# Splitting the second layer's projection by graph on the tensor engine and moving part of it ahead of the fourth layer's transposes

A Trainium2 kernel in raw Bass, reviewed for correctness before it was run.

## The reference

~~~python
import numpy as np
import jax
import jax.numpy as jnp
def _softmax(x, axis=-1):
    return jax.nn.softmax(x, axis=axis)
def _gelu(x):
    return jax.nn.gelu(x, approximate=True)
def _silu(x):
    return jax.nn.silu(x)
def _sigmoid(x):
    return jax.nn.sigmoid(x)
def _layernorm(x, axis=-1, eps=1e-05):
    m = jnp.mean(x, axis=axis, keepdims=True)
    v = jnp.var(x, axis=axis, keepdims=True)
    return (x - m) / jnp.sqrt(v + eps)
def _scatter_add(tgt, idx, src, axis=0):
    return tgt.at[idx].add(src)
def _segment_sum(src, seg, n):
    return jax.ops.segment_sum(src, seg, n)
kernel_name = 'mk_adj_preln_d4_adj_r2_2029e1'
def setup_inputs(seed: int=0):
    np.random.seed(seed)
    _w = jnp.asarray
    def _rec_inputs():
        import jax
        import jax.numpy as jnp
        _gk = jax.random.key(seed)
        x = -0.0002928 + 1 * jax.random.normal(jax.random.fold_in(_gk, 1), (128, 128, 256), jnp.float32)
        _a = jax.random.bernoulli(jax.random.fold_in(_gk, 2), 0.0625, (128, 128, 128))
        _a = jnp.logical_or(_a, jnp.swapaxes(_a, -1, -2))
        _a = jnp.logical_or(_a, jnp.eye(128, dtype=bool))
        _af = _a.astype(jnp.float32)
        _af = _af * jax.random.uniform(jax.random.fold_in(_gk, 3), (128, 128, 128), jnp.float32, 0.05, 1)
        adj = _af
        _nm = jnp.ones((128, 128), dtype=bool)
        nodemask = _nm
        return (x, adj, nodemask)
    x, adj, nodemask = _rec_inputs()
    def _L0_gnn_setup():
        import jax, jax.numpy as jnp
        import numpy as np
        B, N, DIN, DOUT, K = (4, 1024, 256, 256, 3)
        key = jax.random.key(seed)
        ks = jax.random.split(key, 8)
        X = jax.random.normal(ks[0], (B, N, DIN), dtype=jnp.float32)
        A = jax.random.uniform(ks[1], (B, N, N), dtype=jnp.float32)
        Wv = jax.random.normal(ks[2], (DIN, DOUT), dtype=jnp.float32) * 0.02
        bv = jax.random.normal(ks[3], (DOUT,), dtype=jnp.float32) * 0.02
        aw = jax.random.normal(ks[4], (2 * DOUT, 1), dtype=jnp.float32) * 0.05
        ab = jax.random.normal(ks[5], (1,), dtype=jnp.float32) * 0.05
        Wk = jax.random.normal(ks[6], (K, DIN, DOUT), dtype=jnp.float32) * 0.02
        bk = jax.random.normal(ks[7], (K, DOUT), dtype=jnp.float32) * 0.02
        return {'X': X, 'A': A, 'Wv': Wv, 'bv': bv, 'aw': aw, 'ab': ab, 'Wk': Wk, 'bk': bk}
    _L0_gnn_all = _L0_gnn_setup()
    _L0_gnn_in = {k: v for k, v in _L0_gnn_all.items() if k in ('Wv', 'bv', 'aw', 'ab', 'Wk', 'bk')}
    del _L0_gnn_all
    def _L1_gnn_setup():
        import jax, jax.numpy as jnp
        import numpy as np
        IN_F = 256
        OUT_F = 256
        ALPHA = 0.2
        NEG_INF = -9000000000000000.0
        key = jax.random.key(seed)
        k1, k2, k3, k4 = jax.random.split(key, 4)
        B, S = (8, 1024)
        hidden_state = jax.random.normal(k1, (B, S, IN_F), dtype=jnp.float32)
        adjacent_matrix = jax.random.uniform(k2, (B, S, S), dtype=jnp.float32)
        bound = 1.0 / np.sqrt(IN_F)
        W = jax.random.uniform(k3, (IN_F, OUT_F), dtype=jnp.float32, minval=-bound, maxval=bound)
        a_bound = 1.414 * np.sqrt(6.0 / (2 * OUT_F + 1))
        a = jax.random.uniform(k4, (2 * OUT_F, 1), dtype=jnp.float32, minval=-a_bound, maxval=a_bound)
        return {'hidden_state': hidden_state, 'adjacent_matrix': adjacent_matrix, 'W': W, 'a': a}
    _L1_gnn_all = _L1_gnn_setup()
    _L1_gnn_in = {k: v for k, v in _L1_gnn_all.items() if k in ('W', 'a')}
    del _L1_gnn_all
    def _L2_gnn_setup():
        import jax, jax.numpy as jnp
        import numpy as np
        B, N, F_IN, F_HID, F_OUT = (32, 512, 256, 256, 256)
        def _gcn_layer(x, adj, W, b):
            support = jnp.einsum('bnf,fh->bnh', x, W)
            return jnp.einsum('bnm,bmh->bnh', adj, support) + b
        key = jax.random.key(seed)
        ks = jax.random.split(key, 8)
        def xavier(k, fan_in, fan_out):
            bound = float(np.sqrt(6.0 / (fan_in + fan_out)))
            return jax.random.uniform(k, (fan_in, fan_out), jnp.float32, -bound, bound)
        return {'batch_graph': jax.random.normal(ks[0], (B, N, F_IN), jnp.float32), 'adj': jax.random.uniform(ks[1], (B, N, N), jnp.float32), 'W1': xavier(ks[2], F_IN, F_HID), 'b1': jnp.zeros((F_HID,), jnp.float32), 'W2': xavier(ks[3], F_HID, F_HID), 'b2': jnp.zeros((F_HID,), jnp.float32), 'W3': xavier(ks[4], F_HID, F_OUT), 'b3': jnp.zeros((F_OUT,), jnp.float32)}
    _L2_gnn_all = _L2_gnn_setup()
    _L2_gnn_in = {k: v for k, v in _L2_gnn_all.items() if k in ('W1', 'b1', 'W2', 'b2', 'W3', 'b3')}
    del _L2_gnn_all
    def _L3_gnn_setup():
        import jax, jax.numpy as jnp
        import numpy as np
        HEADS = 8
        DIM_HEAD = 64
        LA = 0.33
        LD = 0.33
        LG = 0.33
        key = jax.random.key(seed)
        ks = jax.random.split(key, 6)
        B, N, D = (4, 512, 256)
        inner = HEADS * DIM_HEAD
        x = jax.random.normal(ks[0], (B, N, D), jnp.float32)
        mask = jax.random.uniform(ks[1], (B, N)) < 0.9
        adjacency_mat = (jax.random.uniform(ks[2], (B, N, N)) < 0.05).astype(jnp.float32)
        distance_mat = jax.random.uniform(ks[3], (B, N, N), jnp.float32) * 5.0
        W_qkv = jax.random.normal(ks[4], (D, inner * 3), jnp.float32) * 0.02
        W_out = jax.random.normal(ks[5], (inner, D), jnp.float32) * 0.02
        b_out = jnp.zeros((D,), jnp.float32)
        return {'x': x, 'mask': mask, 'adjacency_mat': adjacency_mat, 'distance_mat': distance_mat, 'W_qkv': W_qkv, 'W_out': W_out, 'b_out': b_out}
    _L3_gnn_all = _L3_gnn_setup()
    _L3_gnn_in = {k: v for k, v in _L3_gnn_all.items() if k in ('W_qkv', 'W_out', 'b_out')}
    del _L3_gnn_all
    return {'x': x, 'adj': adj, 'nodemask': nodemask, 'L0_gnn_Wv': _L0_gnn_in['Wv'], 'L0_gnn_bv': _L0_gnn_in['bv'], 'L0_gnn_aw': _L0_gnn_in['aw'], 'L0_gnn_ab': _L0_gnn_in['ab'], 'L0_gnn_Wk': _L0_gnn_in['Wk'], 'L0_gnn_bk': _L0_gnn_in['bk'], 'L1_gnn_W': _L1_gnn_in['W'], 'L1_gnn_a': _L1_gnn_in['a'], 'L2_gnn_W1': _L2_gnn_in['W1'], 'L2_gnn_b1': _L2_gnn_in['b1'], 'L2_gnn_W2': _L2_gnn_in['W2'], 'L2_gnn_b2': _L2_gnn_in['b2'], 'L2_gnn_W3': _L2_gnn_in['W3'], 'L2_gnn_b3': _L2_gnn_in['b3'], 'L3_gnn_W_qkv': _L3_gnn_in['W_qkv'], 'L3_gnn_W_out': _L3_gnn_in['W_out'], 'L3_gnn_b_out': _L3_gnn_in['b_out']}
def reference(x, adj, nodemask, L0_gnn_Wv, L0_gnn_bv, L0_gnn_aw, L0_gnn_ab, L0_gnn_Wk, L0_gnn_bk, L1_gnn_W, L1_gnn_a, L2_gnn_W1, L2_gnn_b1, L2_gnn_W2, L2_gnn_b2, L2_gnn_W3, L2_gnn_b3, L3_gnn_W_qkv, L3_gnn_W_out, L3_gnn_b_out):
    import jax
    import jax.numpy as jnp
    def _L0_gnn_ref(X, A, Wv, bv, aw, ab, Wk, bk):
        import jax, jax.numpy as jnp
        import numpy as np
        B, N, DIN, DOUT, K = (4, 1024, 256, 256, 3)
        d = Wv.shape[1]
        Xw = X @ Wv + bv
        sj = Xw @ aw[:d, 0]
        si = Xw @ aw[d:, 0]
        e = jax.nn.leaky_relu(sj[:, None, :] + si[:, :, None] + ab[0], negative_slope=0.2)
        alpha_matrix = A * jnp.exp(e)
        transition = alpha_matrix / (jnp.sum(alpha_matrix, axis=-1, keepdims=True) + 1e-12)
        H = jnp.zeros(X.shape[:-1] + (d,), dtype=X.dtype)
        Xk = X
        for k in range(Wk.shape[0]):
            H = H + Xk @ Wk[k] + bk[k]
            Xk = jnp.einsum('bij,bjd->bid', transition, Xk)
        return jax.nn.relu(H)
    def _L1_gnn_ref(hidden_state, adjacent_matrix, W, a):
        import jax, jax.numpy as jnp
        import numpy as np
        IN_F = 256
        OUT_F = 256
        ALPHA = 0.2
        NEG_INF = -9000000000000000.0
        Wh = jnp.einsum('bsi,io->bso', hidden_state, W)
        Wh1 = Wh @ a[:OUT_F, :]
        Wh2 = Wh @ a[OUT_F:, :]
        e = Wh1 + jnp.swapaxes(Wh2, 1, 2)
        e = jax.nn.leaky_relu(e, negative_slope=ALPHA)
        attention = jnp.where(adjacent_matrix > 0.5, e, NEG_INF)
        attention = jax.nn.softmax(attention, axis=1)
        h_prime = jnp.einsum('bst,bto->bso', attention, Wh)
        return jax.nn.elu(h_prime)
    def _L2_gnn_ref(batch_graph, adj, W1, b1, W2, b2, W3, b3):
        import jax, jax.numpy as jnp
        import numpy as np
        B, N, F_IN, F_HID, F_OUT = (32, 512, 256, 256, 256)
        def _gcn_layer(x, adj, W, b):
            support = jnp.einsum('bnf,fh->bnh', x, W)
            return jnp.einsum('bnm,bmh->bnh', adj, support) + b
        x = jax.nn.relu(_gcn_layer(batch_graph, adj, W1, b1))
        x = jax.nn.relu(_gcn_layer(x, adj, W2, b2))
        out = _gcn_layer(x, adj, W3, b3)
        return out
    def _L3_gnn_ref(x, mask, adjacency_mat, distance_mat, W_qkv, W_out, b_out):
        import jax, jax.numpy as jnp
        import numpy as np
        HEADS = 8
        DIM_HEAD = 64
        LA = 0.33
        LD = 0.33
        LG = 0.33
        B, N, _ = x.shape
        scale = DIM_HEAD ** (-0.5)
        qkv = (x @ W_qkv).reshape(B, N, HEADS, 3, DIM_HEAD)
        q, k, v = (jnp.transpose(qkv[..., i, :], (0, 2, 1, 3)) for i in range(3))
        dots = jnp.einsum('bhid,bhjd->bhij', q, k) * scale
        big = jnp.finfo(dots.dtype).max
        m2 = mask[:, None, :, None] & mask[:, None, None, :]
        dots = jnp.where(m2, dots, -big)
        attn = jax.nn.softmax(dots, axis=-1) * LA
        adj = jnp.where(m2, adjacency_mat[:, None], 0.0)
        dist = jnp.where(m2, distance_mat[:, None], big)
        attn = attn + LG * adj + LD * jnp.exp(-dist)
        out = jnp.einsum('bhij,bhjd->bhid', attn, v)
        out = jnp.transpose(out, (0, 2, 1, 3)).reshape(B, N, HEADS * DIM_HEAD)
        return out @ W_out + b_out
    h = jnp.maximum(_layernorm(x, axis=-1), 0.0)
    x = x + _L0_gnn_ref(h, adj, L0_gnn_Wv, L0_gnn_bv, L0_gnn_aw, L0_gnn_ab, L0_gnn_Wk, L0_gnn_bk)
    h = jnp.maximum(_layernorm(x, axis=-1), 0.0)
    x = x + _L1_gnn_ref(h, adj, L1_gnn_W, L1_gnn_a)
    h = jnp.maximum(_layernorm(x, axis=-1), 0.0)
    x = x + _L2_gnn_ref(h, adj, L2_gnn_W1, L2_gnn_b1, L2_gnn_W2, L2_gnn_b2, L2_gnn_W3, L2_gnn_b3)
    h = jnp.maximum(_layernorm(x, axis=-1), 0.0)
    x = x + _L3_gnn_ref(h, nodemask, adj, adj, L3_gnn_W_qkv, L3_gnn_W_out, L3_gnn_b_out)
    return x
_drawn_inputs = setup_inputs
def setup_inputs(seed=0):
    import zlib
    import numpy as np
    out = dict(_drawn_inputs(seed))
    spreads = {'L2_gnn_b1': (0.0, 0.31),
     'L2_gnn_b2': (0.0, 0.8),
     'L2_gnn_b3': (0.0, 2.0),
     'L3_gnn_b_out': (0.0, 2.0)}
    factors = {'L0_gnn_Wv': 8.0, 'L0_gnn_bv': 64.0, 'L0_gnn_aw': 8.0, 'L1_gnn_a': 6.524}
    for name, (base, spread) in spreads.items():
        noise = np.random.default_rng([zlib.crc32(name.encode()), seed]).standard_normal(out[name].shape)
        drawn = base * np.exp(spread * noise) if base else spread * noise
        out[name] = jnp.asarray(drawn.astype(out[name].dtype))
    for name, factor in factors.items():
        out[name] = (out[name] * factor).astype(out[name].dtype)
    return out
~~~

## The kernel before

This version passed the check below.

Parts that the change does not touch are left out, as marked.

~~~python
import concourse.bass as bass
from concourse import mybir
from contextlib import ExitStack
def build(nc, x, adj, nodemask, l0_wv, l0_bv, l0_aw, l0_ab, l0_wk, l0_bk, l1_w, l1_a,
          l2_w1, l2_b1, l2_w2, l2_b2, l2_w3, l2_b3, l3_wqkv, l3_wout, l3_bout, out):
    fp32 = mybir.dt.float32
    f32r = mybir.dt.float32r
    bf16 = mybir.dt.bfloat16
    ALU = mybir.AluOpType
    ACT = mybir.ActivationFunctionType
    AX = mybir.AxisListType
    GRAPHS, N, D = x.shape
    P = 128
    C = D // P
    G = 2
    PAIRS = GRAPHS // G
    HEADS = 8
    DH = l3_wout.shape[0] // HEADS
    INNER = HEADS * DH
    HP = HEADS // 2
    KHOPS = l0_wk.shape[0]
    EXT = D + 2
    EPS = 1e-5
    ROW_EPS = 1e-12
    SLOPE = 0.2
    NEG_INF = -9e15
    CAP = 3e38
    BIG = 2.0 ** 127
    SCALE = float(DH) ** -0.5
    LA = 0.33
    ctx = ExitStack()
    with ctx:
        def sb(name, shape, dt=fp32):
            return ctx.enter_context(nc.sbuf_tensor(name, shape, dt))
# ... lines 35 to 51 left out
        c0 = sb("c0", [P, 1])
        k_hi = sb("k_hi", [P, C, KHOPS, EXT], f32r)
        k_lo = sb("k_lo", [P, C, KHOPS, EXT], f32r)
        w1_hi = sb("w1_hi", [P, C, EXT], f32r)
        w1_lo = sb("w1_lo", [P, C, EXT], f32r)
        gb1 = sb("gb1", [P, C])
        gb2 = sb("gb2", [P, C])
# ... lines 59 to 92 left out
        h0_lo = sb("h0_lo", [P, C, G, N], f32r)
        h1_hi = sb("h1_hi", [P, C, G, N], f32r)
        h1_lo = sb("h1_lo", [P, C, G, N], f32r)
        h3_hi = sb("h3_hi", [P, C, G, N], f32r)
        h3_lo = sb("h3_lo", [P, C, G, N], f32r)
# ... lines 98 to 108 left out
        trT = sb("trT", [P, G, N])
        s2 = sb("s2", [P, G, EXT])
        s1 = sb("s1", [P, G, D])
        xt = sb("xt", [P, G, D])
# ... lines 113 to 151 left out
        f = ctx.enter_context(nc.psum_tensor("f", [P, 4, 512], fp32))
        s_banks = ctx.enter_context(nc.psum_tensor("s_banks", [P, 4, 512], fp32))
        HALF = HEADS // 2
        BANKS = (2, 3, 0, 1)
        def half(tile, q):
            return tile[:, q // 2, HALF * (q % 2):HALF * (q % 2 + 1)]
        names = """
            w_in w_in2 w_in3 w_hi w_att w_c w_bsum w_split w_split3 pad_set id_zero id_set
            mask_pad expo_set x_in adj_in mask_in out_done T_h0 T_adj xr adjT h0_hi h0_lo E0 S2p si z0 l0 e0
            alpha rsume rinv tr TT trT s2 A0 s1 B0 xt x1 T_h1 h1_hi h1_lo Wh cap E1 wh2 z1 l1 em nmax1 p1 rden1 whs
            Hp mn ex rx x2 h2 adjs x2b ZT MM zt_hi zt_lo Y1 y1_hi y1 y1_lo SA supa Y2 y2_hi y2 y2_lo SB supb OUT
            x3 x3b ed bd bT T_h3 h3_hi h3_lo Q q K k_even k_odd V v mrow PV0 PV1 ot0_hi ot1_hi ot0_lo ot1_lo
            W0 W1 x4_0 x4_1 w_split2""".split()
        sem = {n: ctx.enter_context(nc.semaphore(n)) for n in names}
        for k in range(4):
            for n in ("stats", "mv", "veps", "rstd", "hn", "dots", "nm", "pr", "ri", "pn", "PT", "at"):
                sem[f"{n}{k}"] = ctx.enter_context(nc.semaphore(f"{n}_{k}"))
# ... lines 169 to 315 left out
        def _(act):
# ... lines 317 to 332 left out
            def f_s2(n):
                act.wait_ge(sem["S2p"], n)
                copy(s2[:, :, :], f[:, 2:4, 0:EXT]).then_inc(sem["s2"], 1)
            def f_exp0(n):
                act.wait_ge(sem["l0"], n)
# ... lines 338 to 344 left out
            def f_h1(n):
                act.wait_ge(sem["T_h1"], n)
                act.activation(h1_hi[:, :, :, :], s_banks[:, 2, :], ACT.Relu).then_inc(sem["h1_hi"], 1)
            def f_att1(n):
                act.wait_ge(sem["nmax1"], n)
# ... lines 350 to 463 left out
        def _(dve):
# ... lines 465 to 534 left out
            def f_parts1(n):
                dve.wait_ge(sem["Wh"], n)
                dve.tensor_copy(wh2[:, :, :], f[:, 2:4, D:EXT]).then_inc(sem["wh2"], 1)
            def f_logits1(n):
                dve.wait_ge(sem["E1"], n)
# ... lines 540 to 624 left out
            def turn(fn, f0, f1, s, so, after_h0=None, after_rden=None):
# ... lines 626 to 646 left out
                if f1 is not None:
                    lo_relu(1, s_banks[:, 2, :], h1_hi, h1_lo, f1)
                if s is not None:
                    norm_apply(3, x3, s)
# ... lines 651 to 670 left out
                    f_x2(f1)
                    f_x2_sum(f1)
                    dve.wait_ge(sem["x2"], f1)
                    norm_stats(2, x2, f1)
                if s is not None:
                    s_max(0, s)
                    s_max(1, s)
                if f1 is not None:
                    norm_apply(2, x2, f1)
                if f0 is not None:
                    f_cap(f0)
                if s is not None:
                    s_rsum(0, s)
                if f1 is not None:
                    f_h2(f1)
                if s is not None:
                    s_max(2, s)
                    s_rsum(1, s)
                    s_max(3, s)
                    s_at(0, s)
                    s_rsum(2, s)
                if f1 is not None:
                    f_mask(f1)
                if s is not None:
                    s_at(1, s)
                    s_rsum(3, s)
                if f1 is not None:
                    f_zt_lo(f1)
                if fn is not None:
                    f_norm0(fn)
                if s is not None:
                    s_at(2, s)
                    s_at(3, s)
                    s_ot_lo(0, s)
                if fn is not None:
                    norm_apply(0, x0, fn)
                if f1 is not None:
                    s_y_lo(1, f1)
                if f0 is not None:
                    f_xt(f0)
                    f_x1(f0)
                if s is not None:
                    s_ot_lo(1, s)
            turn(1, None, None, None, None)
            dve.wait_ge(sem["w_in"], 16 * LOADS1)
            wl1 = w_raw[:, :, 3 * D:4 * D]
            k = 0
            for c in range(C):
                for j in range(2):
                    dve.tensor_tensor_reduce(out=products[:, k, :], in0=wv_raw[:, c, :], in1=aw_bc[:, j, :], scale=1.0,
                                             scalar=0.0, op0=ALU.mult, op1=ALU.add, accum_out=att0[:, c, j:j + 1])
                    dve.tensor_tensor_reduce(out=products[:, k + 1, :], in0=wl1[:, c, :], in1=a_bc[:, j, :], scale=1.0,
                                             scalar=0.0, op0=ALU.mult, op1=ALU.add, accum_out=att1[:, c, j:j + 1])
                    k += 2
            for j in range(2):
                last = dve.tensor_tensor_reduce(out=products[:, k + j, :], in0=bv_bc[:, :], in1=aw_bc[:, j, :], scale=1.0,
                                                scalar=0.0, op0=ALU.mult, op1=ALU.add, accum_out=c_part[:, j:j + 1])
            last.then_inc(sem["w_att"], 1)
            dve.wait_ge(sem["w_att"], 1)
            dve.tensor_tensor(c_part[:, 2:3], c_part[:, 0:1], c_part[:, 1:2], ALU.add).then_inc(sem["w_c"], 1)
            dve.tensor_tensor(bsum_a[:, :], bk_bc[:, 0, :], bk_bc[:, 1, :], ALU.add).then_inc(sem["w_bsum"], 1)
            dve.wait_ge(sem["w_c"], 1)
            dve.tensor_tensor(c0[:, :], c_part[:, 2:3], ab_bc[:, :], ALU.add)
            dve.wait_ge(sem["w_bsum"], 1)
            dve.tensor_tensor(bsum[:, :], bsum_a[:, :], bk_bc[:, 2, :], ALU.add)
            cols0 = [(k_hi[:, :, j, 0:D], k_lo[:, :, j, 0:D], w_raw[:, :, j * D:(j + 1) * D]) for j in range(KHOPS)]
            cols1 = [(k_hi[:, :, KHOPS - 1, D + i:D + i + 1], k_lo[:, :, KHOPS - 1, D + i:D + i + 1], att0[:, :, 1 - i:2 - i])
                     for i in range(2)]
            cols2 = [(w1_hi[:, :, 0:D], w1_lo[:, :, 0:D], wl1)]
            cols3 = [(w1_hi[:, :, D + i:D + i + 1], w1_lo[:, :, D + i:D + i + 1], att1[:, :, 1 - i:2 - i]) for i in range(2)]
            parts = cols0 + cols1 + cols2 + cols3
            for hi, lo, full in parts:
                last = hi_part(hi, full)
            last.then_inc(sem["w_hi"], 1)
            dve.wait_ge(sem["w_hi"], 1)
            for hi, lo, full in parts:
                last = lo_part(lo, full, hi)
            last.then_inc(sem["w_split"], 1)
            def split_layer2():
                dve.memset(mrow0[:, :, :], 0.0)
                dve.memset(mrow[:, :, :], 0.0)
                dve.memset(mbig[:, :, :], 0.0).then_inc(sem["mask_pad"], 1)
                dve.wait_ge(sem["mask_pad"], 1)
                dve.memset(mrow[0:2, :, :], 1.0)
                dve.memset(mbig[0:2, :, :], -BIG).then_inc(sem["mask_pad"], 1)
                dve.wait_ge(sem["w_in3"], 16 * LOADS3)
                for hi, full in ((g1_hi, g1), (g2_hi, g2), (g3_hi, g3)):
                    hi_part(hi[:, :, :], full[:, :, :])
                hi_part(wout_hi[:, :, :], wout[:, :, :]).then_inc(sem["w_hi"], 1)
                dve.wait_ge(sem["w_hi"], 2)
                for lo, full, hi in ((g1_lo, g1, g1_hi), (g2_lo, g2, g2_hi), (g3_lo, g3, g3_hi)):
                    lo_part(lo[:, :, :], full[:, :, :], hi[:, :, :])
                lo_part(wout_lo[:, :, :], wout[:, :, :], wout_hi[:, :, :]).then_inc(sem["w_split2"], 1)
            def split_qkv():
                dve.wait_ge(sem["w_in2"], 16 * LOADS2)
                hi_part(qkv_hi[:, :, :], w_raw[:, :, :]).then_inc(sem["w_hi"], 1)
                dve.wait_ge(sem["w_hi"], 3)
                lo_part(qkv_lo[:, :, :], w_raw[:, :, :], qkv_hi[:, :, :]).then_inc(sem["w_split3"], 1)
            turn(2, 1, None, None, None, after_h0=split_layer2)
            dve.wait_ge(sem["mask_pad"], 2)
            turn(3, 2, 1, None, None, after_rden=split_qkv)
            turn(4, 3, 2, 1, None)
            with dve.Fori(2, PAIRS - 2) as t:
                turn(t + 3, t + 2, t + 1, t, t - 1)
            turn(None, PAIRS, PAIRS - 1, PAIRS - 2, PAIRS - 3)
            turn(None, None, PAIRS, PAIRS - 1, PAIRS - 2)
            turn(None, None, None, PAIRS, PAIRS - 1)
            turn(None, None, None, None, PAIRS)
        @block.tensor
        def _(pe):
            def mm(o, lhsT, rhs, start=True, stop=True, **kw):
                return pe.matmul(o, lhsT, rhs, start=start, stop=stop, **kw)
            def chunks3(o, pairs, start=True, stop=True, **kw):
                for i, (lh, ll, rh, rl) in enumerate(pairs):
                    mm(o, ll, rh, start=start and i == 0, stop=False, **kw)
                    mm(o, lh, rl, start=False, stop=False, **kw)
                    last = mm(o, lh, rh, start=False, stop=stop and i == len(pairs) - 1, **kw)
                return last
            def transposes(bank, k, n):
                for g in range(G):
                    pe.wait_ge(sem[f"hn{k}"], n * G - (G - 1 - g))
                    for c in range(C):
                        o = (c * G + g) * N
                        last = pe.transpose(bank[:, o:o + N], hn[k][:, g, c * P:(c + 1) * P], ident[:, :])
                return last
            def hi_first(banks, by_chunk=None):
                for c in range(C):
                    if by_chunk is not None:
                        by_chunk(c)
                    for bank in banks:
                        for r, (o, early, _) in enumerate(bank):
                            for i in range(2):
                                mm(o, *early[c * 2 + i], start=(c == 0 and r == 0 and i == 0), stop=False,
                                   skip_group_check=True)
            def lo_last(banks):
                for bank in banks:
                    for o, _, late in bank:
                        for a, b in late:
                            last = mm(o, a, b, start=False, skip_group_check=True)
                return last
            def as_moving(o, w_hi, w_lo, h_hi, h_lo):
                early = [(w(c), h_hi[:, c, :, :]) for c in range(C) for w in (w_lo, w_hi)]
                return o, early, [(w_hi(c), h_lo[:, c, :, :]) for c in range(C)]
            def as_stationary(o, g, h_hi, h_lo, w_hi, w_lo):
                early = [(h_hi[:, c, g, :], w(c)) for c in range(C) for w in (w_lo, w_hi)]
                return o, early, [(h_lo[:, c, g, :], w_hi(c)) for c in range(C)]
            def by_node(hi, lo, g, w_hi, w_lo):
                return [(hi[:, c, g, :], lo[:, c, g, :], w_hi(c), w_lo(c)) for c in range(C)]
            def f_transpose0(n, f1):
                if f1 is not None:
                    pe.wait_ge(sem["s1"], f1)
                transposes(f[:, 0, :], 0, n).then_inc(sem["T_h0"], 1)
            def f_transpose_adj(n, f1):
                pe.wait_ge(sem["adj_in"], 16 * n)
                if f1 is not None:
                    pe.wait_ge(sem["z1"], f1)
                for g in range(G):
                    last = pe.transpose(f[:, 1, g * N:(g + 1) * N], adj_ij[:, g, :], ident[:, :])
                last.then_inc(sem["T_adj"], 1)
            def f_logits0(n):
                pe.wait_ge(sem["s2"], n)
                for g in range(G):
                    last = pe.transpose(s_banks[:, 3, g * N:(g + 1) * N], s2[:, g, D + 1:EXT].broadcast_to([P, N]), ident[:, :])
                last.then_inc(sem["E0"], 1)
            def f_hop2(n, f1):
                pe.wait_ge(sem["h0_lo"], n)
                if f1 is not None:
                    pe.wait_ge(sem["xt"], f1)
                for g in range(G):
                    last = chunks3(f[:, 2 + g, 0:EXT], by_node(h0_hi, h0_lo, g, lambda c: k_hi[:, c, KHOPS - 1, :],
                                                               lambda c: k_lo[:, c, KHOPS - 1, :]))
                last.then_inc(sem["S2p"], 1)
            def f_hop1(n, f1):
                pe.wait_ge(sem["h0_lo"], n)
                for g in range(G):
                    chunks3(f[:, 0, g * D:(g + 1) * D], by_node(h0_hi, h0_lo, g, lambda c: k_hi[:, c, 1, 0:D],
                                                                lambda c: k_lo[:, c, 1, 0:D]),
                            start=(g == 0), stop=False, skip_group_check=True)
            def f_trT(n):
                pe.wait_ge(sem["tr"], n)
                pe.wait_ge(sem["adjT"], n)
                for g in range(G):
                    last = pe.transpose(f[:, 1, g * N:(g + 1) * N], tr[:, g, :], ident[:, :])
                last.then_inc(sem["TT"], 1)
            def f_aggregate(bank, src, made, done, n):
                pe.wait_ge(sem["trT"], n)
                pe.wait_ge(sem[made], n)
                for g in range(G):
                    last = mm(f[:, bank, g * D:(g + 1) * D], trT[:, g, :], src[:, g, 0:D], start=False,
                              skip_group_check=True)
                last.then_inc(sem[done], 1)
            def f_hop0(n, f1):
                if f1 is not None:
                    pe.wait_ge(sem["rx"], f1)
                for g in range(G):
                    chunks3(f[:, 2, g * D:(g + 1) * D], by_node(h0_hi, h0_lo, g, lambda c: k_hi[:, c, 0, 0:D],
                                                                lambda c: k_lo[:, c, 0, 0:D]),
                            start=(g == 0), stop=False, skip_group_check=True)
            def f_transpose1(n):
                transposes(s_banks[:, 2, :], 1, n).then_inc(sem["T_h1"], 1)
            def f_products1(n, f0):
                pe.wait_ge(sem["h1_lo"], n)
                if f0 is not None:
                    pe.wait_ge(sem["s2"], f0)
                for g in range(G):
                    last = chunks3(f[:, 2 + g, 0:EXT], by_node(h1_hi, h1_lo, g, lambda c: w1_hi[:, c, :],
                                                               lambda c: w1_lo[:, c, :]))
                last.then_inc(sem["Wh"], 1)
            def f_logits1(n, s):
                pe.wait_ge(sem["wh2"], n)
                if s is not None:
                    pe.wait_ge(sem["bT"], s)
                for g in range(G):
                    last = pe.transpose(f[:, 1, g * N:(g + 1) * N], wh2[:, g, 1:2].broadcast_to([P, N]), ident[:, :])
                last.then_inc(sem["E1"], 1)
            def f_attend1(n):
                pe.wait_ge(sem["whs"], n)
                for g in range(G):
                    last = mm(f[:, 2, g * D:(g + 1) * D], p1[:, g, :], whs[:, g, :])
                last.then_inc(sem["Hp"], 1)
            def f_aggregate_h(n):
                pe.wait_ge(sem["h2"], n)
                pe.wait_ge(sem["adjs"], n)
                for c in range(C):
                    for g in range(G):
                        o = (c * G + g) * N
                        last = mm(f[:, 1, o:o + N], h2[:, g, c * P:(c + 1) * P], adjs[:, g, :])
                last.then_inc(sem["ZT"], 1)
            def s_mask(n):
                pe.wait_ge(sem["mrow"], n)
                for g in range(G):
                    last = mm(f[:, 1, g * N:(g + 1) * N], mrow0[:, g, :], mrow0[:, g, :])
                last.then_inc(sem["MM"], 1)
            def s_first(n):
                pe.wait_ge(sem["zt_lo"], n)
                for o in range(C):
                    cols = slice(o * P, (o + 1) * P)
                    last = chunks3(f[:, 3, o * G * N:(o + 1) * G * N],
                                   [(g1_hi[:, c, cols], g1_lo[:, c, cols], zt_hi[:, c, :], zt_lo[:, c, :]) for c in range(C)])
                last.then_inc(sem["Y1"], 1)
            def s_support(bank, w_hi, w_lo):
                return [[as_stationary(s_banks[:, bank, g * D:(g + 1) * D], g, y_hi[:, :, :].rearrange("p c (g n) -> p c g n", g=G),
                                       y_lo[:, :, :].rearrange("p c (g n) -> p c g n", g=G),
                                       lambda c: w_hi[:, c, :], lambda c: w_lo[:, c, :]) for g in range(G)]]
            def s_support_a(n):
                a = s_support(2, g2_hi, g2_lo)
                pe.wait_ge(sem["y1_lo"], n)
                hi_first(a)
                lo_last(a).then_inc(sem["SA"], 1)
            def s_support_b(n, so):
                pe.wait_ge(sem["y2_hi"], n)
                if so is not None:
                    pe.wait_ge(sem["x4_0"], so)
                b = s_support(1, g3_hi, g3_lo)
                hi_first(b)
                pe.wait_ge(sem["y2_lo"], n)
                lo_last(b).then_inc(sem["SB"], 1)
            def s_second(n):
                pe.wait_ge(sem["supa"], n)
                for o in range(C):
                    for g in range(G):
                        a = (o * G + g) * N
                        last = mm(s_banks[:, 3, a:a + N], sup[:, g, o * P:(o + 1) * P], adjs[:, g, :])
                last.then_inc(sem["Y2"], 1)
            def s_third(n):
                pe.wait_ge(sem["supb"], n)
                for g in range(G):
                    mm(s_banks[:, g, 0:D], adjs[:, g, :], sup[:, g, :]).then_inc(sem["OUT"], 1)
            def s_transpose3(n, f1):
                if f1 is not None:
                    pe.wait_ge(sem["h1_lo"], f1)
                transposes(s_banks[:, 2, :], 3, n).then_inc(sem["T_h3"], 1)
            def s_heads(kind, bank):
                def region(hp):
                    a = kind * INNER + hp * P
                    return as_moving(s_banks[:, bank + hp // 2, (hp % 2) * G * N:(hp % 2 + 1) * G * N],
                                     lambda c: qkv_hi[:, c, a:a + P], lambda c: qkv_lo[:, c, a:a + P], h3_hi, h3_lo)
                return [[region(hp) for hp in range(b * HP // 2, (b + 1) * HP // 2)] for b in range(2)]
            def s_queries_hi(n):
                q = s_heads(0, 0)
                hi_first(q, lambda c: pe.wait_ge(sem["h3_hi"], n * C - (C - 1 - c)))
            def s_queries_lo(n):
                q = s_heads(0, 0)
                pe.wait_ge(sem["h3_lo"], n)
                lo_last(q).then_inc(sem["Q"], 1)
            def s_keys(n, f0, so):
                if so is not None:
                    pe.wait_ge(sem["x4_1"], so)
                if f0 is not None:
                    pe.wait_ge(sem["z0"], f0)
                k = s_heads(1, 2)
                hi_first(k)
                lo_last(k).then_inc(sem["K"], 1)
            def s_values(g, n):
                pe.wait_ge(sem["q"], n)
                a = 2 * INNER
                last = chunks3(s_banks[:, g, :], by_node(h3_hi, h3_lo, g, lambda c: qkv_hi[:, c, a:a + INNER],
                                                         lambda c: qkv_lo[:, c, a:a + INNER]))
                if g == G - 1:
                    last.then_inc(sem["V"], 1)
            def s_dots(q, n):
                if q == 0:
                    pe.wait_ge(sem["k_even"], n)
                    pe.wait_ge(sem["k_odd"], n)
                if q == 2:
                    pe.wait_ge(sem["v"], n)
                g, bank = q // 2, s_banks[:, BANKS[q], :]
                mm(bank, mrow[:, g, :], mbig[:, g, :].unsqueeze(1).broadcast_to([P, HALF, N]), stop=False,
                   skip_group_check=True)
                for i in range(2):
                    hp = 2 * (q % 2) + i
                    last = mm(bank[:, i * 2 * N:(i + 1) * 2 * N], qT[:, hp, g, :], kbd[:, hp, g, :, :], start=False,
                              skip_group_check=True)
                last.then_inc(sem[f"dots{q}"], 1)
            def s_transpose_p(q, n):
                pe.wait_ge(sem[f"pn{q}"], n)
                for i in range(HALF):
                    last = pe.transpose(s_banks[:, BANKS[q], i * N:(i + 1) * N], half(pn, q)[:, i, :], ident[:, :])
                last.then_inc(sem[f"PT{q}"], 1)
            def s_attend(q, n):
                g = q // 2
                pe.wait_ge(sem[f"at{q}"], n)
                for i in range(HALF):
                    h = HALF * (q % 2) + i
                    rows, hp = (h % 2) * DH, h // 2
                    last = mm(s_banks[rows:rows + DH, BANKS[2 * g], hp * N:(hp + 1) * N], v[:, g, h * DH:(h + 1) * DH],
                              at[:, g, h, :])
                if q % 2 == 1:
                    last.then_inc(sem[f"PV{g}"], 1)
            def s_project(g, n, part, free):
                if part == 0:
                    pe.wait_ge(sem[f"ot{g}_lo"], n)
                    if free is not None:
                        pe.wait_ge(*free)
                o = s_banks[:, 1, 0:D] if g == 0 else s_banks[:, 3, D:2 * D]
                last = chunks3(o, [(ot_hi[:, g, hp, :], ot_lo[:, g, hp, :], wout_hi[:, hp, :], wout_lo[:, hp, :])
                                   for hp in range(part * HP // 2, (part + 1) * HP // 2)],
                               start=(part == 0), stop=(part == 1), skip_group_check=True)
                if part == 1:
                    last.then_inc(sem[f"W{g}"], 1)
            def turn(f0, f1, s, so):
                if f0 is not None:
                    f_transpose0(f0, f1)
                if s is not None:
                    s_support_a(s)
                    s_mask(s)
                if so is not None:
                    s_project(0, so, 1, None)
                if s is not None:
                    s_second(s)
                if f0 is not None:
                    f_hop2(f0, f1)
                if s is not None:
                    s_support_b(s, so)
                if f1 is not None:
                    f_transpose1(f1)
                if f0 is not None:
                    f_logits0(f0)
                if s is not None:
                    s_third(s)
                if f0 is not None:
                    f_hop1(f0, f1)
                if so is not None:
                    s_project(1, so, 0, None if f0 is None else (sem["z0"], f0))
                    s_project(1, so, 1, None)
                if s is not None:
                    s_transpose3(s, f1)
                if f1 is not None:
                    f_products1(f1, f0)
                if s is not None:
                    s_queries_hi(s)
                if f1 is not None:
                    f_logits1(f1, s)
                if s is not None:
                    s_queries_lo(s)
                    s_keys(s, f0, so)
                    s_values(0, s)
                if f1 is not None:
                    f_attend1(f1)
                if s is not None:
                    s_values(1, s)
                if f0 is not None:
                    f_transpose_adj(f0, f1)
                if s is not None:
                    s_dots(0, s)
                    s_dots(1, s)
                if f0 is not None:
                    f_trT(f0)
                if s is not None:
                    s_dots(2, s)
                    s_dots(3, s)
                if f0 is not None:
                    f_aggregate(0, s2, "s2", "A0", f0)
                if s is not None:
                    s_transpose_p(0, s)
                if f0 is not None:
                    f_hop0(f0, f1)
                if s is not None:
                    s_transpose_p(1, s)
                if f1 is not None:
                    f_aggregate_h(f1)
                if s is not None:
                    s_attend(0, s)
                    s_transpose_p(2, s)
                    s_attend(1, s)
                    s_transpose_p(3, s)
                if f1 is not None:
                    s_first(f1)
                if f0 is not None:
                    f_aggregate(2, s1, "s1", "B0", f0)
                if s is not None:
                    s_attend(2, s)
                    s_project(0, s, 0, (sem["at3"], s))
                    s_attend(3, s)
            pe.wait_ge(sem["id_set"], 1)
            pe.wait_ge(sem["w_split"], 1)
            turn(1, None, None, None)
            pe.wait_ge(sem["w_split2"], 1)
            turn(2, 1, None, None)
            pe.wait_ge(sem["pad_set"], 1)
            pe.wait_ge(sem["w_split3"], 1)
            turn(3, 2, 1, None)
            with pe.Fori(2, PAIRS - 1) as t:
                turn(t + 2, t + 1, t, t - 1)
            turn(None, PAIRS, PAIRS - 1, PAIRS - 2)
            turn(None, None, PAIRS, PAIRS - 1)
            turn(None, None, None, PAIRS)
_INS = ["x", "adj", "nodemask", "L0_gnn_Wv", "L0_gnn_bv", "L0_gnn_aw", "L0_gnn_ab", "L0_gnn_Wk", "L0_gnn_bk",
        "L1_gnn_W", "L1_gnn_a", "L2_gnn_W1", "L2_gnn_b1", "L2_gnn_W2", "L2_gnn_b2", "L2_gnn_W3", "L2_gnn_b3",
        "L3_gnn_W_qkv", "L3_gnn_W_out", "L3_gnn_b_out"]
def kernel(**inputs):
    import numpy as _np
    import concourse.bacc as _bacc
    from concourse import mybir as _mybir
    from concourse.bass_utils import run_bass_kernel_spmd as _run
    nc = _bacc.Bacc("TRN2", target_bir_lowering=False, num_devices=1)
    arrays, args = {}, []
    for name in _INS:
        a = _np.ascontiguousarray(inputs[name])
        if a.dtype == bool:
            a = a.view(_np.uint8)
        arrays[f"in_{name}"] = a
        args.append(nc.dram_tensor(f"in_{name}", a.shape, _mybir.dt.from_np(a.dtype), kind="ExternalInput").ap())
    shape = inputs["x"].shape
    args.append(nc.dram_tensor("out_x", shape, _mybir.dt.float32, kind="ExternalOutput").ap())
    build(nc, *args)
    r = _run(nc, [arrays], core_ids=[0])
    return r.results[0]["out_x"]
~~~

## The change

The tensor engine's turn used to transpose the fourth layer's normalised activations and only then run the second layer's projection for both graphs of a pair. The projection is now issued one graph at a time. Graph 0 goes ahead of the transposes, so the tensor engine has work while the vector engine finishes `hn3`, and graph 1 stays after them. The completion semaphore `Wh` is still raised once per pair, by the last matmul of graph 1.

~~~diff
--- before.py
+++ after.py
@@ -867,16 +867,16 @@
                                                                 lambda c: k_lo[:, c, 0, 0:D]),
                             start=(g == 0), stop=False, skip_group_check=True)
             def f_transpose1(n):
                 transposes(s_banks[:, 2, :], 1, n).then_inc(sem["T_h1"], 1)
-            def f_products1(n, f0):
+            def f_products1(g, n, f0):
                 pe.wait_ge(sem["h1_lo"], n)
                 if f0 is not None:
                     pe.wait_ge(sem["s2"], f0)
-                for g in range(G):
-                    last = chunks3(f[:, 2 + g, 0:EXT], by_node(h1_hi, h1_lo, g, lambda c: w1_hi[:, c, :],
-                                                               lambda c: w1_lo[:, c, :]))
-                last.then_inc(sem["Wh"], 1)
+                last = chunks3(f[:, 2 + g, 0:EXT], by_node(h1_hi, h1_lo, g, lambda c: w1_hi[:, c, :],
+                                                           lambda c: w1_lo[:, c, :]))
+                if g == G - 1:
+                    last.then_inc(sem["Wh"], 1)
             def f_logits1(n, s):
                 pe.wait_ge(sem["wh2"], n)
                 if s is not None:
                     pe.wait_ge(sem["bT"], s)
@@ -1032,12 +1032,14 @@
                     f_hop1(f0, f1)
                 if so is not None:
                     s_project(1, so, 0, None if f0 is None else (sem["z0"], f0))
                     s_project(1, so, 1, None)
+                if f1 is not None:
+                    f_products1(0, f1, f0)
                 if s is not None:
                     s_transpose3(s, f1)
                 if f1 is not None:
-                    f_products1(f1, f0)
+                    f_products1(1, f1, f0)
                 if s is not None:
                     s_queries_hi(s)
                 if f1 is not None:
                     f_logits1(f1, s)
~~~

## The check

The check is the build for the chip, then a run in the instruction-level simulator with its race detector on. The run must end, and the outputs must be finite and agree with the reference within bounds. The ways it can end:

A. it passes
B. a data race: two accesses to the same memory (SBUF, PSUM or DRAM) that nothing orders, a PSUM bank conflict among them
C. a semaphore race: a wait that different increments can meet, or an increment or clear that is not ordered with a wait and can change what the wait sees
D. deadlock or hang: instructions wait on each other for ever, whether the build finds the cycle, the simulator stops, or the run times out
E. NaN or inf turns up in an output or on the way
F. wrong values: finite, but they differ from the reference by more than the check allows
G. a read of memory that was never written or still holds another tile's data, or an access out of bounds
H. the build refuses the kernel: no space, an operand or instruction that the hardware rules do not allow, or a check of the builder such as low-precision accumulation
I. the chip stops the program with an error

## The review, before the run

**What moves.** `f_products1(0, f1, f0)` now precedes `s_transpose3(s, f1)`, and `f_products1(1, f1, f0)` takes the old place. With C = 2, each call is one `chunks3` chain of six matmuls. Only graph 0's six cross the transposes. No other engine's program changes.

**Deadlock (least trusted place).** A wait moved earlier on the in-order tensor queue could close a cycle, so both waits of the moved call need checking.
- `pe.wait_ge(sem["h1_lo"], n)` with n = f1 was already the first wait of `s_transpose3(s, f1)`, which stood at this point. If `s` is None, the projection already stood here.
- `pe.wait_ge(sem["s2"], f0)` was already passed in the same turn, by `f_logits0(f0)`.

So the tensor engine blocks on nothing earlier than before. On the vector engine `lo_relu(1, ...)` for `f1` precedes `norm_apply(3, x3, s)`, so `h1_lo` does not depend on the delayed transposes. `T_h3` now comes six matmuls later, but those matmuls need nothing from its consumers.

**PSUM `f[:, 2]`, steady state.** Order within the turn:
- `f_hop2` writes banks 2 and 3.
- The scalar engine copies `f[:, 2:4, 0:EXT]` into `s2` and raises `s2`.
- Graph 0 overwrites bank 2 after waiting on that value.

The previous pair's aggregate in bank 2 was released earlier, by `f_hop2`'s wait on `xt` at f1. The `hn3` wait that graph 0 now skips protected no access to bank 2.

**PSUM, f0 None.** This is `turn(None, PAIRS, PAIRS - 1, PAIRS - 2)`. Bank 2 last held B0 of pair 64, read by `f_xt`. `h1_lo` at 64 follows through x1, the normalisation, `T_h1` and `h1`, so that read is finished. Bank 3 held Y1 of pair 63. `s_support_a` waits on `y1_lo` earlier in the turn, and graph 1 has not moved.

**Readers of the result.** `f_parts1` waits on `Wh` before reading `f[:, 2:4, D:EXT]`. `Wh` rides on the last matmul of graph 1. Matmuls complete in program order (the Trainium skill, "TensorE: Matmul & The Clock Gate"), so it covers graph 0 as well. No other engine touches bank 2 or 3 between the `s2` copy and `Wh`, so no bank conflict appears.

**Semaphore counts.** `if g == G - 1` gives one increment per pair, 64 in total over prologue, loop and epilogue, as before. The repeated waits are monotone `wait_ge` on values already reached. Everything that relied on `Wh` following `T_h3` still holds, since graph 1 is issued after the transposes.

**`s_banks[:, 2]`.** `s_transpose3` overwrites the bank that h1 was read from, and it keeps its own `h1_lo` wait. Graph 0 does not touch that bank.

**h1 reuse.** The next `h1_hi` write waits on the next `T_h1`, issued by the tensor engine after both projection calls. The operands therefore stay alive across the inserted transposes.

**Accumulation groups.** Each `chunks3` call uses the default `start=True`, `stop=True`, so graph 0's group closes before the transposes. They go to a different PSUM tensor and cannot clear its written bits. A 258-column fp32 output is 1032 bytes, inside one 2 KiB bank. The still-open hop1 group is in `f[:, 0]`.

**Indices and build.** `2 + g` gives banks 2 and 3 as before. The lambdas take only `c`, and `by_node` consumes `g` at once. The only caller uses the new signature. Shapes, dtypes and order of summation are unchanged, so the numerics are identical.

**Weights.** `w1_hi` and `w1_lo` are covered by the tensor engine's initial wait on `w_split`.

Chances: A 95%, B 1.5%, C 0.5%, D 1.5%, E 0.2%, F 0.5%, G 0.3%, H 0.4%, I 0.1%.

Forecast: A

## The result

The version passed the check.

## Which parts matter

Each of these was run through the same check:

- the change without its part at lines 875 to 878 (from `for g in range(G):`) of the kernel before: failed with a data race ("PsumBankConflict: PSUM bank conflict (core 0): DVE READ(f) and the earlier PE WRITE(f) both use PSUM bank 2, partitions 0-31, and nothing orders them: the earlier instruction is PE instruction #97 and engine DVE is only synchronized with PE instructions through #96. Two engines may not access one 2048-byte PSUM bank within the same 32-partition quadrant at the same time, reads included and whether or not their bytes overlap (here partitions 0-127 on PE and 0-127 on DVE): the bank is one single-ported RAM per partition and the hardware does not arbitrate.")
- the change without its part at lines 1036 to 1036 (from `if s is not None:`) of the kernel before: gave wrong values ("output 0 (128, 128, 256): relative error 1.738e-01 (under 2e-2 is asked for); farthest at (46, 12, 115): -55.32563781738281 for -288.91668701171875")

## Why

**One `Wh` increment per pair.** The vector engine's `f_parts1` has `dve.wait_ge(sem["Wh"], n)` and then reads both graphs' banks, `f[:, 2:4, D:EXT]`. With the projection split into two calls, only the second may raise the semaphore: `if g == G - 1:` followed by `last.then_inc(sem["Wh"], 1)`. The changed code therefore raises it once per pair, 64 times for PAIRS = 64.

The first run with a part left out decides this place. There the old loop `for g in range(G):` stayed in the body while the function was called twice, so each call wrote both banks and raised `Wh`. The wait passed after the first call while the second rewrote bank 2. The tool reported that DVE "is only synchronized with PE instructions through #96" against a write by #97.

The numbers fit a count of matmuls and transposes starting from 1.
- The first turn issues 4 + 12 + 2 + 12 + 2 + 2 + 2 + 12 + 2 = 50.
- `turn(2, 1, None, None)` issues 4 + 12 + 4 + 2 + 12 = 34 before the projection.
- The first call's 12 then end at 96, so 97 is the first matmul of the second call.

**Both graphs must be issued.** The second run left out the inserted call `f_products1(0, f1, f0)`. `Wh` still rose once per pair, from graph 1, so waits and counts were all satisfied and the reported failure was one of values. Bank 2 then held earlier finite results: in a turn with f0 these are the columns `f_hop2` had written, which the `s2` copy had already taken. The outcome was a relative error of 1.738e-01 against 2e-2. The farthest element is in graph 46, an even index. That fits graph 0 of a pair if pairs are consecutive graphs, but the load lines are left out.

**Bank 2 before the early write.** In a turn with f0, the scalar engine's `copy(s2[:, :, :], f[:, 2:4, 0:EXT]).then_inc(sem["s2"], 1)` must finish before graph 0's chain overwrites bank 2. `pe.wait_ge(sem["s2"], f0)` orders it. `s_third`, `f_hop1` and the two `s_project` calls do not matter here, because `f_logits0` earlier in the same turn already waits on `s2`. Dropping the wait from the moved call would therefore probably do no harm in those turns (not run).

**Operands.** `pe.wait_ge(sem["h1_lo"], n)` stands at the head of each call. Without it in the first call, the matmuls could read `h1_hi` and `h1_lo` while they are being written (not run).

**No new cycle of waits.** At the moved point the tensor engine waits on `h1_lo` at f1 and on `s2` at f0. In turns with s, `s_transpose3` began with the same `h1_lo` wait at this spot, and without s the projection already stood here; the `s2` wait had been passed. On the vector engine `lo_relu(1, s_banks[:, 2, :], h1_hi, h1_lo, f1)` comes before `norm_apply(3, x3, s)`, so `h1_lo` does not need the delayed transposes. The passing run ended, which agrees.

**Accumulation.** Graph 0's chain opens and closes its group in bank 2 of `f`. The transposes write `s_banks`, and the open hop1 group is in bank 0 of `f`, so no start flag reaches another group's bits.

**Not settled.** No run dropped either wait, raised `Wh` on graph 0's last matmul in the split form, or timed the change. Much of the scalar and vector programs is left out, so the claim that nothing else touches banks 2 and 3 in that window cannot be read off the code; the clean race detector shows that no unordered access does.

## On a chip

The one increment on graph 1's last matmul covers graph 0 only because matmuls complete in program order, which the Trainium skill ("TensorE: Matmul & The Clock Gate") states for the silicon. Whether the earlier issue saves any time on a chip rests on nothing shown.

## The review in hindsight

The forecast was right. The deciding step was "`if g == G - 1` gives one increment per pair, 64 in total", joined to the point that `f_parts1` reads both banks after one wait. The first run with a part left out broke exactly that and got the bank conflict.

Its reading of bank 2, that graph 0 overwrites it only after the `s2` copy, agrees with the passing run; neither run with a part left out tested that order.

It named the deadlock as the least trusted place and closed it by finding both waits already passed or already standing there. That was sound, though neither run with a part left out touched it. At least one sentence went beyond the printed code: "No other engine touches bank 2 or 3 between the `s2` copy and `Wh`" was stated without a line, and parts of the scalar and vector programs are not printed. The passing run shows no unordered access there, which is what the argument needs; it does not show that nothing else touches the banks.

## What to carry to other kernels

When a routine that raises a semaphore once is split into several calls, count its increments again: in the run that kept the old loop, one extra increment per pair let the reader start while the tensor engine was still writing the bank. Check also that every piece is still issued, because a missing piece with the right count can satisfy every wait and, as here, show as wrong values from stale PSUM. One increment on the last matmul can cover the earlier pieces, since the Trainium skill says matmuls complete in program order.
